# A change to a kernel

A Trainium2 kernel in Tile. Each change is traced through the code before it is run; then its result is given, and at the end why.

## The inputs

The reference program's inputs, by name, type and shape:

~~~text
x: float32 [8, 100, 1024]
ctx_2048: float32 [8, 722, 1024]
L0_attn_Wq: float32 [1024, 1024]
L0_attn_Wk: float32 [1024, 1024]
L0_attn_Wv: float32 [1024, 2048]
L0_attn_Wg: float32 [1024, 2048]
L0_attn_Wo: float32 [2048, 1024]
L0_attn_g_norm_weight: float32 [256]
L0_xattn_wq: float32 [1024, 2048]
L0_xattn_wk: float32 [1024, 512]
L0_xattn_wv: float32 [1024, 512]
L0_xattn_wo: float32 [2048, 1024]
L0_xattn_wk_ctx: float32 [1024, 512]
L0_xattn_wv_ctx: float32 [1024, 512]
L0_xattn_q_norm_w: float32 [128]
L0_xattn_k_norm_w: float32 [128]
L0_ffn_w_gate: float32 [4096, 1024]
L0_ffn_w_up: float32 [4096, 1024]
L0_ffn_w_down: float32 [1024, 4096]
~~~

## The kernel

This version passes the check below.

~~~python
import math
import concourse.bass as bass
import concourse.tile as tile
from concourse import bass_isa, mybir
from concourse.masks import make_identity
from concourse._compat import with_exitstack
F32 = mybir.dt.float32
FR = mybir.dt.float32r
AF = mybir.ActivationFunctionType
ALU = mybir.AluOpType
PSUM = bass.MemoryType.PSUM
DRAM = bass.MemoryType.DRAM
RED = bass_isa.ReduceOp
P = 128
B, T, D = 8, 100, 1024
NB = 4
N = NB * T
KT = D // P
QT = KT // 2
SC, SH = 722, 362
SN = [SH, SC - SH]
NC = 7
ORDER = (6, 5, 0, 1, 2, 3, 4)
C5 = SC - 5 * P
R6 = SC + T - 6 * P
T6 = T - R6
N6 = 4 * R6
NH1 = 8
NKV = 4
NHID = 32
GRP = 4
UNITS = NHID // 2
NE = 6
LAST = 3
CUT = 4 * T
NEG = -1.0e30
LN_EXP = "natural_log_exp_and_others"
@with_exitstack
def decoder_layer(ctx, tc, xT, cT, w1, wo1, w2, wo2, wc, w3, wd, gw, qw, kw, trig, dec, mask, out):
    nc = tc.nc
    def sbuf(name, bufs, side=None):
        return tc.tile_pool(name=name, bufs=bufs, side=side, reuse_waits="tile")
    cp = ctx.enter_context(sbuf("const", 1))
    wp = ctx.enter_context(sbuf("wp", 1))
    dr = ctx.enter_context(tc.tile_pool(name="dr", bufs=1, space=DRAM))
    ps = ctx.enter_context(tc.tile_pool(name="ps", bufs=1, space=PSUM))
    banks = {"a": 3, "s": 4, "v": 1}
    def bank(tag):
        return ps.tile([P, 512], F32, tag=tag, name=tag, bufs=banks[tag])
    def f32(ap):
        return ap.bitcast(F32)
    def bt(ap):
        return ap.rearrange("p (b t) -> p b t", b=NB)
    def split(dst, src):
        split2(dst[:, 0], dst[:, 1], src)
    def split2(hi, lo, src):
        nc.scalar.copy(hi, src)
        nc.vector.tensor_tensor(lo, src, f32(hi), ALU.subtract)
    def load_w(src):
        st = wp.tile([P, KT * P], F32, tag="wst", name="wst", bufs=3)
        nc.sync.dma_start(out=st, in_=src)
        w = wp.tile([P, 2, KT * P], FR, tag="w", name="w", bufs=4)
        split(w, st)
        return w
    def load_ws(i):
        w = wp.tile([P, 2, KT * P], FR, tag="w", name="w", bufs=4)
        nc.sync.dma_start(out=f32(w), in_=f32(wcd[i]))
        return w
    def mm3(acc, lh, ll, rh, rl, start, stop):
        nc.tensor.matmul(acc, lh, rh, start=start, stop=False)
        nc.tensor.matmul(acc, lh, rl, start=False, stop=False)
        nc.tensor.matmul(acc, ll, rh, start=False, stop=stop)
    def mmw(acc, w, k, rh, rl, start, stop):
        c = slice(k * P, (k + 1) * P)
        mm3(acc, w[:, 0, c], w[:, 1, c], rh, rl, start, stop)
    turn = [0]
    def acc_tag():
        turn[0] += 1
        return "aaasss"[turn[0] % 6]
    def proj(w, z, n=N, tag="a"):
        acc = bank(tag)[:, :n]
        for k in range(KT):
            t = z[k // QT]
            mmw(acc, w, k, t[:, 0, k % QT, :n], t[:, 1, k % QT, :n], k == 0, k == KT - 1)
        return acc
    def ln_exp():
        tc.keep_in_program_order(nc.scalar.preload_act_table_set(LN_EXP))
    def inv_root(pool, ss, eps, n=N):
        r = pool.tile([P, n], F32, tag="r0", name="r0")
        nc.scalar.activation(r, ss, AF.Ln, bias=eps)
        nc.scalar.activation(r, r, AF.Exp, scale=-0.5)
        q = pool.tile([P, n], F32, tag="r1", name="r1")
        nc.scalar.activation(q, r, AF.Square)
        nc.vector.scalar_tensor_tensor(q, ss, eps, q, ALU.add, ALU.mult)
        nc.vector.scalar_tensor_tensor(q, q, 3.0, r, ALU.subtract, ALU.mult)
        return q
    def all_red(pool, x, tag, op=RED.add):
        y = pool.tile([P, N], F32, tag=tag, name=tag)
        nc.gpsimd.partition_all_reduce(y, x, P, op)
        return y
    def rope(pool, acc, cosw, sinw, tag="t1"):
        t1 = pool.tile([P, N], F32, tag=tag, name=tag)
        t2 = pool.tile([P, N], F32, tag="t2", name="t2")
        a = bt(acc)
        h = P // 2
        nc.vector.tensor_tensor(bt(t1), a, cosw[:, None, :].to_broadcast([P, NB, T]), ALU.mult)
        nc.vector.tensor_tensor(bt(t2[0:h]), a[h:P], sinw[h:P, None, :].to_broadcast([h, NB, T]), ALU.mult)
        nc.vector.tensor_tensor(bt(t2[h:P]), a[0:h], sinw[0:h, None, :].to_broadcast([h, NB, T]), ALU.mult)
        nc.vector.tensor_tensor(t1, t1, t2, ALU.add)
        return t1
    def tokens_first(pool, acc):
        vt = pool.tile([P, N], F32, tag="vt", name="vt", bufs=1)
        nc.scalar.copy(vt, acc)
        tr = bank("s")
        for b in range(NB):
            nc.tensor.transpose(tr[0:T, b * P:(b + 1) * P], vt[:, b * T:(b + 1) * T], ident)
        return tr[0:T]
    o1d = dr.tile([NH1, P, 2, 2, 2, N], FR, name="o1d")
    qd = dr.tile([NKV, 4, P, B, 2, T], FR, name="qd")
    kd = dr.tile([NKV, P, B, 2, T], FR, name="kd")
    vd = dr.tile([NKV, T, B, 2, P], FR, name="vd")
    o2d = dr.tile([B, P, NKV, 4, 2, T], FR, name="o2d")
    zd = dr.tile([2, P, KT, N], F32, name="zd")
    zd2 = dr.tile([2, P, KT, N], F32, name="zd2")
    wcd = dr.tile([2 * NKV, P, 2, KT * P], FR, name="wcd")
    bigpool = sbuf("big", 2 * KT // QT)
    bp = bigpool.__enter__()
    def big(shape):
        return bp.tile(shape, FR, tag="big", name="big")
    ident = cp.tile([P, P], F32, name="ident")
    make_identity(nc, ident)
    onem = cp.tile([P, P], F32, name="onem")
    nc.vector.memset(onem, 1.0 / D)
    onem7 = cp.tile([P, P], F32, name="onem7")
    nc.vector.memset(onem7, 1.0 / (D - P))
    def const(v, name):
        t = cp.tile([P, 1], F32, name=name)
        nc.vector.memset(t, v)
        return t
    eps_ln = const(1e-5, "eps_ln")
    eps_o = const(256e-5, "eps_o")
    eps_k = const(128e-6, "eps_k")
    rks = []
    for i in range(2):
        rk = cp.tile([P, 6], F32, name=f"rk{i}")
        nc.vector.memset(rk, 1.0)
        rks.append(rk)
    msk = cp.tile([P, 2, T], F32, name="msk")
    wts = cp.tile([P, 4], F32, name="wts")
    gws = cp.tile([P, 2], F32, name="gws")
    kws = cp.tile([P, 1], F32, name="kws")
    tq = cp.tile([P, 2, T], F32, name="tq")
    tk = cp.tile([P, 2, T], F32, name="tk")
    def load_constants(p):
        trg = p.tile([P, 4, T], F32, name="trg", bufs=1)
        dcy = p.tile([T, NH1, T], F32, name="dcy", bufs=1)
        nc.sync.dma_start(out=trg, in_=trig)
        nc.sync.dma_start(out=dcy, in_=dec)
        nc.sync.dma_start(out=msk, in_=mask)
        nc.sync.dma_start(out=wts[:, 0:2], in_=gw)
        nc.sync.dma_start(out=wts[:, 2:3], in_=qw)
        nc.sync.dma_start(out=wts[:, 3:4], in_=kw)
        nc.vector.tensor_scalar(gws, wts[:, 0:2], -8.0, None, ALU.mult)
        nc.vector.tensor_scalar(kws, wts[:, 3:4], -0.5 * math.sqrt(P), None, ALU.mult)
        nc.vector.tensor_scalar(tq, trg[:, 2:4], wts[:, 2:3], None, ALU.mult)
        nc.vector.tensor_scalar(tk, trg[:, 2:4], wts[:, 3:4], None, ALU.mult)
        return trg, dcy
    def out_proj(half, w, load_o, res, yp, ybufs, p, make_z, dst, after=None):
        og = load_o(half)
        y = yp.tile([P, KT, N], F32, tag="y", name="y", bufs=ybufs)
        s1 = p.tile([P, N], F32, tag="s1", name="s1", bufs=2)
        first = 4 if half == 0 else 1
        for ms in [range(first)] + [[m] for m in range(first, KT)]:
            accs = [bank(("aaasaaaa", "sssaaass")[half][m])[:, :N] for m in ms]
            for c in range(2):
                for m, acc in zip(ms, accs):
                    wt = load_w(w[m, c])
                    for k in range(KT):
                        kt = c * KT + k
                        rh, rl = og(kt)
                        a = acc if len(rh.shape) == 2 else bt(acc)
                        mmw(a, wt, k, rh, rl, kt == 0, kt == 2 * KT - 1)
            for m, acc in zip(ms, accs):
                rs = yp.tile([P, N], F32, tag="rs", name="rs", bufs=2)
                nc.sync.dma_start(out=rs, in_=res[half, :, m])
                if half == 1 and m == KT - 1:
                    early = norm_early(y, s1, onem7, p, KT - 1)
                    nc.vector.tensor_tensor(rs, rs, early[0], ALU.subtract)
                nc.vector.tensor_tensor(y[:, m], acc, rs, ALU.add)
                if half == 0 or m < KT - 1:
                    add_up(s1, y, m)
        z = make_z(half)
        if half == 0:
            norm(y, s1, p, lambda m: dst[half, :, m], z)
        else:
            norm_late(y, early, p, KT - 1, lambda m: dst[half, :, m], z)
        if after is not None:
            after(half, y)
        return z
    def add_up(s1, y, m):
        if m > 0:
            nc.vector.tensor_tensor(s1, y[:, 0] if m == 1 else s1, y[:, m], ALU.add)
    def squares(y, p, ms):
        s2 = None
        for m in ms:
            sq = p.tile([P, y.shape[2]], F32, tag="sq", name="sq", bufs=2)
            nc.scalar.activation(sq, y[:, m], AF.Square)
            if s2 is None:
                s2 = sq
            else:
                s3 = p.tile([P, y.shape[2]], F32, tag="s2", name="s2", bufs=2)
                nc.vector.tensor_tensor(s3, s2, sq, ALU.add)
                s2 = s3
        return s2
    def scaled(y, r, dst, z=None):
        for m in range(KT):
            nc.vector.scalar_tensor_tensor(y[:, m], y[:, m], -0.5, r, ALU.mult, ALU.mult)
            if z is not None:
                split(z[m // QT][:, :, m % QT], y[:, m])
            nc.sync.dma_start(out=dst(m), in_=y[:, m])
    def norm(y, s1, p, dst, z=None):
        n = y.shape[2]
        mean = bank("s")[:, :n]
        nc.tensor.matmul(mean, onem, s1, start=True, stop=True)
        for m in range(KT):
            nc.vector.tensor_tensor(y[:, m], y[:, m], mean, ALU.subtract)
        var = bank("v")[:, :n]
        nc.tensor.matmul(var, onem, squares(y, p, range(KT)), start=True, stop=True)
        vs = p.tile([P, n], F32, tag="vs", name="vs")
        nc.scalar.copy(vs, var)
        r = inv_root(p, vs, eps_ln, n)
        scaled(y, r, dst, z)
    def norm_early(y, s1, ones, p, ne):
        n = y.shape[2]
        mean = bank("s")[:, :n]
        nc.tensor.matmul(mean, ones, s1, start=True, stop=True)
        for m in range(ne):
            nc.vector.tensor_tensor(y[:, m], y[:, m], mean, ALU.subtract)
        var = bank("v")[:, :n]
        nc.tensor.matmul(var, onem, squares(y, p, range(ne)), start=True, stop=False)
        return mean, var
    def norm_late(y, early, p, ne, dst, z=None):
        n = y.shape[2]
        late = range(ne, KT)
        delta = bank("s")[:, :n]
        for m in late:
            nc.tensor.matmul(delta, onem, y[:, m], start=m == ne, stop=m == KT - 1)
        for m in late:
            nc.tensor.matmul(early[1], onem, squares(y, p, [m]), start=False, stop=m == KT - 1)
        vs = p.tile([P, n], F32, tag="vs", name="vs")
        nc.scalar.activation(vs, delta, AF.Square)
        nc.vector.tensor_tensor(vs, early[1], vs, ALU.subtract)
        r = inv_root(p, vs, eps_ln, n)
        for m in range(KT):
            nc.vector.tensor_tensor(y[:, m], y[:, m], delta, ALU.subtract)
        scaled(y, r, dst, z)
    with sbuf("l1", 2) as p:
        x = []
        for half in range(2):
            z = [big([P, 2, QT, N]) for _ in range(2)]
            if half == 0:
                w0 = load_w(w1[0, 0])
            for k in range(0, KT, 2):
                xs = p.tile([P, 2, N], F32, tag="xs", name="xs", bufs=4)
                nc.sync.dma_start(out=xs, in_=xT[half, :, k:k + 2])
                for i in range(2):
                    split(z[k // QT][:, :, k % QT + i], xs[:, i])
            if half == 0:
                trg, dcy = load_constants(p)
            x.append(z)
        for h in range(NH1):
            qk = [[None, None], [None, None]]
            for i in range(2):
                w = w0 if h == 0 and i == 0 else load_w(w1[h, i])
                for half in range(2):
                    t = rope(p, proj(w, x[half]), trg[:, 2 * i], trg[:, 2 * i + 1], f"qk{i}")
                    qk[i][half] = t
            v = [[None, None], [None, None]]
            for blk in range(2):
                w = load_w(w1[h, 2 + blk])
                for half in range(2):
                    tr = tokens_first(p, proj(w, x[half]))
                    vv = p.tile([T, NB * P], F32, tag=f"v{blk}", name="vv")
                    nc.scalar.copy(vv, tr)
                    v[half][blk] = vv
            oo, sq = [[None, None], [None, None]], [[None, None], [None, None]]
            for half in range(2):
                q, k = qk[0][half], qk[1][half]
                pf = p.tile([T, NB, T], F32, tag="pf", name="pf")
                s = bt(bank("v")[0:T, :N])
                for b in range(NB):
                    e = slice(b * T, (b + 1) * T)
                    nc.tensor.matmul(s[:, b], k[:, e], q[:, e], start=True, stop=True)
                nc.vector.tensor_tensor(pf, s, dcy[:, h, None, :].to_broadcast([T, NB, T]), ALU.mult)
                for blk in range(2):
                    vv = v[half][blk]
                    ot = p.tile([P, N], F32, tag=f"ot{blk}", name="ot")
                    o = bank("s")[:, :N]
                    for b in range(NB):
                        nc.tensor.matmul(bt(o)[:, b], vv[:, b * P:(b + 1) * P], pf[:, b], start=True, stop=True)
                    nc.scalar.copy(ot, o)
                    s_ = p.tile([P, N], F32, tag=f"sq{blk}", name="sq")
                    nc.scalar.activation(s_, ot, AF.Square)
                    oo[half][blk] = ot
                    sq[half][blk] = s_
                nc.vector.tensor_tensor(sq[half][0], sq[half][0], sq[half][1], ALU.add)
            w = load_w(wc[h])
            nc.sync.dma_start(out=f32(wcd[h]), in_=f32(w))
            wg = [load_w(w1[h, 4 + blk]) for blk in range(2)]
            g = [[None, None], [None, None]]
            for half in range(2):
                for blk in range(2):
                    gs = p.tile([P, N], F32, tag=f"g{blk}", name="gs")
                    nc.scalar.activation(gs, proj(wg[blk], x[half]), AF.Silu)
                    g[half][blk] = gs
            ln_exp()
            for half in range(2):
                r = inv_root(p, all_red(p, sq[half][0], "ss"), eps_o)
                for blk in range(2):
                    t = oo[half][blk]
                    nc.vector.scalar_tensor_tensor(t, t, gws[:, blk:blk + 1], r, ALU.mult, ALU.mult)
                    nc.vector.tensor_tensor(t, t, g[half][blk], ALU.mult)
                    of = p.tile([P, 2, N], FR, tag="of", name="of")
                    split(of, t)
                    nc.sync.dma_start(out=f32(o1d[h, :, half, blk]), in_=f32(of))
    def load_o1(half):
        t = [big([P, 2, 2, 2, N]) for _ in range(4)]
        for h in range(NH1):
            nc.sync.dma_start(out=f32(t[h // 2][:, h % 2]), in_=f32(o1d[h, :, half]))
        return lambda k: (t[k // 4][:, k // 2 % 2, k % 2, 0], t[k // 4][:, k // 2 % 2, k % 2, 1])
    z1pool = sbuf("z1", 4)
    z1p = z1pool.__enter__()
    with sbuf("ln1", 1) as p:
        z1 = [out_proj(half, wo1, load_o1, xT, p, 2, p, lambda _: [z1p.tile([P, 2, QT, N], FR, tag="z", name="z")
                                                                 for _ in range(2)], zd) for half in range(2)]
    kapool = sbuf("ka", 2, "right")
    ka = kapool.__enter__()
    with sbuf("l2", 2) as p:
        for kv in range(NKV):
            for i0, i1 in ((0, 4), (4, 6)) if kv == 0 else ((0, 2), (2, 4), (4, 6)):
                ws = [load_w(w2[kv, i]) for i in range(i0, i1)]
                for half in range(2):
                    bs = slice(half * NB, (half + 1) * NB)
                    for i in range(i0, i1):
                        acc = proj(ws[i - i0], z1[half], tag=acc_tag())
                        if i == 5:
                            tr = tokens_first(p, acc).rearrange("p (b d) -> p b d", b=NB)
                            vs = p.tile([T, NB, 2, P], FR, tag="vs", name="vs", bufs=1)
                            split2(vs[:, :, 0], vs[:, :, 1], tr)
                            nc.sync.dma_start(out=f32(vd[kv, :, bs]), in_=f32(vs))
                            continue
                        sq = p.tile([P, N], F32, tag="sq", name="sq")
                        nc.scalar.activation(sq, acc, AF.Square)
                        ss = all_red(p, sq, "ss")
                        tb = tq if i < 4 else tk
                        t = rope(p, acc, tb[:, 0], tb[:, 1])
                        r = inv_root(p, ss, eps_k)
                        nc.vector.scalar_tensor_tensor(
                            t, t, -0.5 if i < 4 else -0.5 * math.sqrt(P), r, ALU.mult, ALU.mult)
                        d = p.tile([P, NB, 2, T], FR, tag="d", name="d", bufs=3)
                        split2(d[:, :, 0], d[:, :, 1], bt(t))
                        nc.sync.dma_start(out=f32(qd[kv, i, :, bs] if i < 4 else kd[kv, :, bs]), in_=f32(d))
    z1pool.__exit__(None, None, None)
    y2pool = sbuf("y2", 1)
    y2p = y2pool.__enter__()
    with sbuf("cx", 2) as p, sbuf("c1", 1) as p1:
        for b in range(B):
            cz = []
            for hf in range(2):
                n = SN[hf]
                z = [big([P, 2, QT, SH]) for _ in range(2)]
                for k in range(0, KT, 2):
                    cs = wp.tile([P, KT * P], F32, tag="wst", name="cs", bufs=3)
                    cs = cs[:, :2 * n].rearrange("p (k n) -> p k n", k=2)
                    nc.sync.dma_start(out=cs, in_=cT[b, :, k:k + 2, hf * SH:hf * SH + n])
                    split(z[k // QT][:, :, k % QT:k % QT + 2, :n], cs)
                cz.append(z)
            for kv in range(NKV):
                kall = ka.tile([P, 2, SC + T], FR, tag="kall", name="kall")
                nc.sync.dma_start(out=f32(kall[:, :, SC:]), in_=f32(kd[kv, :, b]))
                vall = p.tile([P, NC, 2, P], FR, tag="vall", name="vall")
                nc.sync.dma_start(out=f32(vall[C5:P, 5]), in_=f32(vd[kv, 0:P - C5, b]))
                nc.sync.dma_start(out=f32(vall[0:R6, 6]), in_=f32(vd[kv, P - C5:T, b]))
                q = p.tile([P, 4, 2, T], FR, tag="q", name="q")
                nc.sync.dma_start(out=f32(q).rearrange("p h l t -> p h (l t)"),
                                  in_=f32(qd[kv, :, :, b]).rearrange("h p l t -> p h (l t)"))
                wk, wv = load_ws(2 * kv), load_ws(2 * kv + 1)
                sq = ka.tile([P, SC], F32, tag="ksq", name="ksq", bufs=1)
                ss = ka.tile([P, 6 * P], F32, tag="kss", name="kss", bufs=1)
                nc.gpsimd.memset(ss[:, SC:], 1.0)
                for hf in range(2):
                    n, at = SN[hf], slice(hf * SH, hf * SH + SN[hf])
                    acc = proj(wk, cz[hf], n)
                    nc.scalar.activation(sq[:, at], acc, AF.Square)
                    nc.gpsimd.partition_all_reduce(ss[:, at], sq[:, at], P, RED.add)
                    nc.scalar.activation(kall[:, 0, at], acc, AF.Copy, scale=kws)
                    nc.vector.scalar_tensor_tensor(kall[:, 1, at], acc, kws, f32(kall[:, 0, at]), ALU.mult, ALU.subtract)
                vt = p.tile([P, SC], F32, bufs=1, tag="cvt", name="cvt")
                for hf in range(2):
                    nc.scalar.copy(vt[:, hf * SH:hf * SH + SN[hf]], proj(wv, cz[hf], SN[hf]))
                for c0, c1, rows in ((0, 3, P), (3, 5, P), (5, 6, C5)):
                    tr = bank("s")
                    for c in range(c0, c1):
                        nc.tensor.transpose(tr[0:rows, (c - c0) * P:(c - c0 + 1) * P], vt[:, c * P:c * P + rows], ident)
                    src = tr[0:rows, 0:(c1 - c0) * P].rearrange("p (c d) -> p c d", d=P)
                    split2(vall[0:rows, c0:c1, 0], vall[0:rows, c0:c1, 1], src)
                row = dr.tile([6, P], F32, tag="row", name="row", bufs=2)
                nc.sync.dma_start(out=row.rearrange("c p -> (c p)")[None, :], in_=ss[0:1])
                rr = p.tile([P, 6], F32, tag="rr", name="rr")
                with nc.allow_non_contiguous_dma("a row turned into a column"):
                    nc.sync.dma_start(out=rr, in_=row.rearrange("c p -> p c"))
                r0 = p.tile([P, 6], F32, tag="rr0", name="rr0")
                nc.scalar.activation(r0, rr, AF.Ln, bias=eps_k)
                nc.scalar.activation(r0, r0, AF.Exp, scale=-0.5)
                r1 = p.tile([P, 6], F32, tag="rr1", name="rr1")
                nc.vector.tensor_tensor(r1, r0, r0, ALU.mult)
                nc.vector.scalar_tensor_tensor(r1, rr, eps_k, r1, ALU.add, ALU.mult)
                rk = rks[kv % 2]
                nc.vector.scalar_tensor_tensor(rk[:, 0:5], r1[:, 0:5], 3.0, r0[:, 0:5], ALU.subtract, ALU.mult)
                nc.vector.scalar_tensor_tensor(rk[0:C5, 5:6], r1[0:C5, 5:6], 3.0, r0[0:C5, 5:6], ALU.subtract, ALU.mult)
                s = p1.tile([P, NC, N], F32, tag="s", name="s")
                mx = p.tile([P, N], F32, tag="mx", name="mx")
                def part(ap, c):
                    ap = bt(ap)
                    return ap[0:R6, :, T6:] if c == 6 else ap
                for j, c in enumerate(ORDER):
                    rows, n, t0 = (R6, N6, T6) if c == 6 else (P, N, 0)
                    sp = bank("s")[0:rows, :n]
                    kh, kl = (kall[:, i, c * P:c * P + rows] for i in range(2))
                    mm3(bt(sp), kh, kl, q[:, :, 0, t0:], q[:, :, 1, t0:], True, True)
                    sc = s[0:rows, j, :n]
                    if c >= 5:
                        nc.vector.scalar_tensor_tensor(
                            bt(sc), bt(sp), rk[:, 5:6] if c == 5 else 1.0,
                            msk[0:rows, c - 5, None, t0:].to_broadcast([rows, 4, T - t0]), ALU.mult, ALU.add)
                    else:
                        nc.scalar.activation(sc, sp, AF.Copy, scale=rk[:, c:c + 1])
                        nc.vector.tensor_tensor(mx, s[:, 1] if j == 2 else mx, sc, ALU.max)
                    if j == 2:
                        m6 = part(mx, 6)
                        nc.vector.tensor_tensor(m6, m6, bt(s[0:R6, 0, :N6]), ALU.max)
                mb = all_red(p, mx, "mb", RED.max)
                ph = p1.tile([P, NC, N], FR, tag="ph", name="ph")
                pl = p1.tile([P, NC, N], FR, tag="pl", name="pl")
                sm = p.tile([P, N], F32, tag="mx", name="sm")
                for j0, j1 in ((0, 1), (1, 3), (3, 5), (5, 7)):
                    if j0 == 0:
                        e = s[0:R6, 0, :N6]
                        nc.vector.tensor_tensor(bt(e), bt(e), part(mb, 6), ALU.subtract)
                        hl = ph[0:R6, 0, :N6], pl[0:R6, 0, :N6]
                    else:
                        e = s[:, j0:j1]
                        nc.vector.tensor_tensor(e, e, mb[:, None, :].to_broadcast([P, j1 - j0, N]), ALU.subtract)
                        hl = ph[:, j0:j1], pl[:, j0:j1]
                    nc.scalar.activation(e, e, AF.Exp)
                    split2(*hl, e)
                    for j in range(max(j0, 2), j1):
                        nc.vector.tensor_tensor(sm, s[:, 1] if j == 2 else sm, s[:, j], ALU.add)
                    if j0 == 1:
                        s6 = part(sm, 6)
                        nc.vector.tensor_tensor(s6, s6, bt(s[0:R6, 0, :N6]), ALU.add)
                sb = all_red(p, sm, "mb")
                ov = bank("v")[:, :N]
                for j in (1, 0, 2, 3, 4, 5, 6):
                    c = ORDER[j]
                    rows, n = (R6, N6) if c == 6 else (P, N)
                    o = bt(ov)[:, :, T6:] if c == 6 else bt(ov)
                    mm3(o, vall[0:rows, c, 0], vall[0:rows, c, 1], bt(ph[0:rows, j, :n]), bt(pl[0:rows, j, :n]),
                        j == 1, j == NC - 1)
                r = p.tile([P, N], F32, bufs=1, tag="r0", name="r0")
                nc.scalar.activation(r, sb, AF.Ln)
                nc.scalar.activation(r, r, AF.Exp, scale=-1.0)
                nc.vector.tensor_tensor(sb, sb, r, ALU.mult)
                nc.vector.scalar_tensor_tensor(r, sb, 2.0, r, ALU.subtract, ALU.mult)
                of = p.tile([P, N], F32, bufs=1, tag="ofs", name="ofs")
                nc.vector.scalar_tensor_tensor(of, ov, -1.0, r, ALU.mult, ALU.mult)
                oh = p.tile([P, 4, 2, T], FR, bufs=1, tag="oh", name="oh")
                split2(oh[:, :, 0], oh[:, :, 1], bt(of))
                nc.sync.dma_start(out=f32(o2d[b, :, kv]), in_=f32(oh))
    def load_o2(half):
        t = [big([P, NB, 4, 2, T]) for _ in range(NKV)]
        for g in range(NKV):
            nc.sync.dma_start(
                out=f32(t[g]).rearrange("p b h l t -> p b (h l t)"),
                in_=f32(o2d[half * NB:(half + 1) * NB, :, g]).rearrange("b p h l t -> p b (h l t)"))
        return lambda k: (t[k // 4][:, :, k % 4, 0], t[k // 4][:, :, k % 4, 1])
    kapool.__exit__(None, None, None)
    fp = ctx.enter_context(sbuf("fp", 1, "right"))
    z2pool = sbuf("z2", 1, "right")
    z2p = z2pool.__enter__()
    zb, ys = {}, []
    def z_tile(name):
        return z2p.tile([P, 2, QT, N], FR, tag=name, name=name)
    def temp(bufs=8):
        return fp.tile([P, N], F32, tag="s", name="s", bufs=bufs)
    zz = fp.tile([P, 2, 2, QT, N], FR, tag="y2", name="zz")
    def make_z2(half):
        if half == 0:
            return [z_tile("b11"), zz[:, 0]]
        return [zz[:, 1], z_tile("b22")]
    def mix(dst, pairs):
        for j, (a, b, op) in enumerate(pairs):
            if not isinstance(a, bass.AP):
                rs = y2p.tile([P, N], F32, tag="rs", name="rs", bufs=2)
                nc.sync.dma_start(out=rs, in_=zd2[0, :, a])
                a = rs
            t = y2p.tile([P, N], F32, tag="mix", name="mix")
            nc.vector.tensor_tensor(t, a, b, op)
            split(dst[:, :, j], t)
    def after2(half, y):
        ys.append(y)
        if half == 0:
            zb["b21-b11"] = z_tile("b21-b11")
            mix(zb["b21-b11"], [(y[:, QT + j], y[:, j], ALU.subtract) for j in range(QT)])
    def mix_all(y):
        js = range(QT)
        for name, pairs in (("b11+b22", [(j, y[:, QT + j], ALU.add) for j in js]),
                            ("b12-b22", [(y[:, j], y[:, QT + j], ALU.subtract) for j in js]),
                            ("b21+b22", [(QT + j, y[:, QT + j], ALU.add) for j in js]),
                            ("b11+b12", [(j, y[:, j], ALU.add) for j in js])):
            zb[name] = big([P, 2, QT, N])
            mix(zb[name], pairs)
    with sbuf("lnp2", 1) as p:
        z2 = [out_proj(half, wo2, load_o2, zd, y2p, 1, p, make_z2, zd2, after2) for half in range(2)]
    zb["b11"], zb["b22"] = z2[0][0], z2[1][1]
    ring = [0]
    def next_bank():
        ring[0] += 1
        return bank("aaassssv"[ring[0] % 8])[:, :N]
    H = QT * P
    def load_raw(src):
        st = wp.tile([P, KT * P], F32, tag="wst", name="wst", bufs=3)
        nc.sync.dma_start(out=st, in_=src)
        return st
    def w_pair(*ops):
        w = wp.tile([P, 2, KT * P], FR, tag="w", name="w", bufs=4)
        for c, (x, y, op, keep) in enumerate(ops):
            t = x
            if y is not None:
                t = fp.tile([P, H], F32, tag="as", name="as") if keep else x
                nc.vector.tensor_tensor(t, x, y, op)
            e = slice(c * H, (c + 1) * H)
            split2(w[:, 0, e], w[:, 1, e], t)
        return w
    def first_pair(i, part, r1=None):
        r1 = load_raw(w3[i + 1, part]) if r1 is None else r1
        a21, a22 = r1[:, :H], r1[:, H:]
        return w_pair((a21, a22, ALU.add, True), (a22, None, None, True))
    def seven(i, part, t0=None):
        r0, r1 = load_raw(w3[i, part]), load_raw(w3[i + 1, part])
        a11, a12, a21, a22 = r0[:, :H], r0[:, H:], r1[:, :H], r1[:, H:]
        t0 = first_pair(i, part, r1) if t0 is None else t0
        t1 = w_pair((a11, a22, ALU.add, True), (a11, None, None, True))
        t2 = w_pair((a12, a22, ALU.subtract, True), (a21, a11, ALU.subtract, False))
        t3 = w_pair((a11, a12, ALU.add, False))
        def prod(w, c, z):
            acc = next_bank()
            for k in range(QT):
                e = slice(c * H + k * P, c * H + (k + 1) * P)
                mm3(acc, w[:, 0, e], w[:, 1, e], zb[z][:, 0, k], zb[z][:, 1, k], k == 0, k == QT - 1)
            return acc
        def copied(acc):
            t = temp()
            nc.scalar.copy(t, acc)
            return t
        def add(t, x, y, op=ALU.add):
            nc.vector.tensor_tensor(t, x, y, op)
        s2 = copied(prod(t0, 0, "b11"))
        s4 = copied(prod(t0, 1, "b21-b11"))
        add(s2, s2, s4)
        s1 = copied(prod(t1, 0, "b11+b22"))
        add(s1, s1, s4)
        add(s4, s1, s2, ALU.subtract)
        s3 = copied(prod(t1, 1, "b12-b22"))
        add(s4, s4, s3)
        add(s1, s1, prod(t2, 0, "b21+b22"))
        add(s4, s4, prod(t2, 1, "b11+b12"))
        m5 = prod(t3, 0, "b22")
        add(s1, s1, m5, ALU.subtract)
        add(s3, s3, m5)
        return s1, s3, s2, s4
    ws = [[load_w(w3[i, part]) for part in range(2)] for i in range(2)]
    gs = []
    for half in range(2):
        for i in range(2):
            ag, au = (proj(w, z2[half], tag=acc_tag()) for w in ws[i])
            t = temp()
            nc.scalar.activation(t, ag, AF.Silu)
            nc.vector.tensor_tensor(t, t, au, ALU.mult)
            gs.append(t)
    t0s = [first_pair(2, part) for part in range(2)]
    mix_all(ys[1])
    y2pool.__exit__(None, None, None)
    with sbuf("ff", 1) as p:
        def new_hid():
            return [p.tile([P, 2, 2 * N], FR, tag="hd", name="hd", bufs=4) for _ in range(2)]
        def gate(i, t0=None):
            g = seven(i, 0, t0)
            for t in g:
                nc.scalar.activation(t, t, AF.Silu)
            return g
        def hidden(i, g, t0=None, make=new_hid):
            u = seven(i, 1, t0)
            hid = make()
            for n, (a, b) in enumerate(zip(g, u)):
                nc.vector.tensor_tensor(a, a, b, ALU.mult)
                split(hid[n // 2][:, :, n % 2 * N:(n % 2 + 1) * N], a)
            return hid
        def load_wd(u, mq):
            return load_w(wd[u, mq])
        def into_y2(ws, hid, m, a, e):
            acc = bank(acc_tag())[:, :e - a]
            for k, h in enumerate(hid):
                mmw(acc, ws[k // 2], m % QT * 2 + k % 2, h[:, 0, a:e], h[:, 1, a:e], k == 0, k == len(hid) - 1)
            nc.vector.tensor_tensor(y2[:, m, a:e], y2[:, m, a:e], acc, ALU.add)
        def down(units, hid):
            for mq in range(2):
                ws = [load_wd(u, mq) for u in units]
                for m in range(mq * QT, (mq + 1) * QT):
                    for half in range(2):
                        into_y2(ws, hid, m, half * N, (half + 1) * N)
        hid = new_hid()
        for n, t in enumerate(gs):
            split(hid[n % 2][:, :, n // 2 * N:(n // 2 + 1) * N], t)
        y2 = fp.tile([P, KT, 2 * N], F32, tag="y2", name="y2")
        for half in range(2):
            nc.sync.dma_start(out=y2[:, :, half * N:(half + 1) * N], in_=zd2[half])
        g = gate(2, t0s[0])
        hid += hidden(2, g, t0s[1])
        units = [0, 1]
        for u in range(2, UNITS - 1):
            g = gate(2 * u)
            if len(units) == 2 or u == UNITS - LAST + 1:
                down(units, hid)
                units, hid = [], []
            hid += hidden(2 * u, g)
            units.append(u)
        def last_hid():
            z2pool.__exit__(None, None, None)
            lp = ctx.enter_context(sbuf("last", 1, "right"))
            return [lp.tile([P, 2, 2 * N], FR, tag=f"hd{i}", name="hd") for i in range(2)]
        g = gate(2 * UNITS - 2)
        hid += hidden(2 * UNITS - 2, g, make=last_hid)
        units.append(UNITS - 1)
        ln_exp()
        ws = [[load_wd(u, mq) for u in units] for mq in range(2)]
        with sbuf("ln3", 2, "right") as lnp:
            ones6 = lnp.tile([P, P], F32, tag="ones6", name="ones6", bufs=1)
            nc.vector.memset(ones6, 1.0 / (NE * P))
            for a, e in ((0, CUT), (CUT, 2 * N)):
                s1 = lnp.tile([P, e - a], F32, tag="s1", name="s1", bufs=2)
                y = y2[:, :, a:e]
                for m in range(KT):
                    if a > 0 and m >= NE:
                        if m == NE:
                            early = norm_early(y, s1, ones6, lnp, NE)
                        nc.vector.tensor_tensor(y[:, m], y[:, m], early[0], ALU.subtract)
                    into_y2(ws[m // QT], hid, m, a, e)
                    if a == 0 or m < NE:
                        add_up(s1, y, m)
                if a == 0:
                    norm(y, s1, lnp, lambda m: out[:, m, a:e])
                else:
                    norm_late(y, early, lnp, NE, lambda m: out[:, m, a:e])
    bigpool.__exit__(None, None, None)
def _chunks(w, n):
    import numpy as np
    K, M = w.shape
    a = w.reshape(K // (n * P), n, P, M // P, P)
    return np.ascontiguousarray(a.transpose(3, 0, 2, 1, 4)).reshape(M // P, K // (n * P), P, n * P)
def _constants():
    import numpy as np
    inv = 1.0 / 10000.0 ** (np.arange(0, P, 2, dtype=np.float32) / np.float32(P))
    fr = np.arange(T, dtype=np.float32)[:, None] * inv.astype(np.float32)[None, :]
    cos, sin = np.cos(fr).T, np.sin(fr).T
    c = np.concatenate([cos, cos], 0)
    s = np.concatenate([sin, -sin], 0)
    sc = np.float32(P ** -0.5)
    trig = np.stack([c * sc, s * sc, c, s], 1).astype(np.float32)
    gamma = 1.0 - np.exp2(-5.0 - np.arange(NH1, dtype=np.float64))
    i = np.arange(T)
    diff = i[None, :] - i[:, None]
    d = np.where(diff[None] >= 0, np.exp2(np.log2(gamma)[:, None, None] * np.maximum(diff, 0)[None]), 0.0)
    dec = np.ascontiguousarray(d.transpose(1, 0, 2)).astype(np.float32)
    own = np.where(diff < 0, np.float32(NEG), np.float32(0.0)).astype(np.float32)
    mask = np.zeros((P, 2, T), np.float32)
    mask[C5:, 0] = own[:P - C5]
    mask[:R6, 1] = own[P - C5:]
    return trig, dec, mask
def kernel(**inputs):
    import numpy as np
    import concourse.bacc as bacc
    from concourse.bass_utils import run_bass_kernel_spmd as run
    a = {k: np.asarray(v) for k, v in inputs.items()}
    xT = a["x"].reshape(2, N, KT, P).transpose(0, 3, 2, 1)
    cT = a["ctx_2048"].reshape(B, SC, KT, P).transpose(0, 3, 2, 1)
    q, k, v, g = (_chunks(a["L0_attn_W" + c], KT)[:, 0] for c in "qkvg")
    w1 = np.concatenate([q[:, None], k[:, None], v.reshape(NH1, 2, P, -1), g.reshape(NH1, 2, P, -1)], 1)
    wo1 = _chunks(a["L0_attn_Wo"], KT)
    q, k, v = (_chunks(a["L0_xattn_w" + c], KT)[:, 0] for c in "qkv")
    w2 = np.concatenate([q.reshape(NKV, 4, P, -1), k[:, None], v[:, None]], 1)
    wo2 = _chunks(a["L0_xattn_wo"], KT)
    k, v = (_chunks(a["L0_xattn_w%s_ctx" % c], KT)[:, 0] for c in "kv")
    wc = np.stack([k, v], 1).reshape(2 * NKV, P, -1)
    g, u = (_chunks(a["L0_ffn_w_" + c].T, KT)[:, 0] for c in ("gate", "up"))
    w3 = np.stack([g, u], 1)
    wd = _chunks(a["L0_ffn_w_down"].T, 2).reshape(2, QT, UNITS, P, 2 * P).transpose(2, 0, 3, 1, 4)
    wd = wd.reshape(UNITS, 2, P, KT * P)
    gw = a["L0_attn_g_norm_weight"].reshape(2, P).T
    qw = a["L0_xattn_q_norm_w"].reshape(P, 1)
    kw = a["L0_xattn_k_norm_w"].reshape(P, 1)
    trig, dec, mask = _constants()
    ins = dict(xT=xT, cT=cT, w1=w1, wo1=wo1, w2=w2, wo2=wo2, wc=wc, w3=w3, wd=wd, gw=gw, qw=qw, kw=kw,
               trig=trig, dec=dec, mask=mask)
    nc = bacc.Bacc("TRN2", target_bir_lowering=False, num_devices=1)
    arrays, args = {}, []
    for name, arr in ins.items():
        arr = np.ascontiguousarray(arr)
        arrays["in_" + name] = arr
        args.append(nc.dram_tensor("in_" + name, arr.shape, mybir.dt.from_np(arr.dtype), kind="ExternalInput").ap())
    args.append(nc.dram_tensor("out_y", (P, KT, 2 * N), F32, kind="ExternalOutput").ap())
    with tile.TileContext(nc, schedule_with_timeline_sim=True) as tc:
        decoder_layer(tc, *args)
    r = run(nc, [arrays], core_ids=[0])
    y = np.asarray(r.results[0]["out_y"])
    return np.ascontiguousarray(y.reshape(P, KT, B, T).transpose(2, 3, 1, 0)).reshape(B, T, D)
~~~

## The check

Each version is built for the chip and then run in the instruction-level simulator with its race detector on. The run must end, and the outputs must be finite and agree with the reference within bounds. A version can fail by a data race, a semaphore race, a deadlock, NaN or inf, wrong values, a read of memory that it has not written, or a refusal by the build. The simulator fills memory that was never written with NaN and refuses most reads of bytes that still belong to an earlier tile. Tile gives a tile its slot at its first write; tiles of one tag take their slots in the order in which the code first writes them, while other ready work may be reordered; a deadlock over slots is found when the kernel is built.

## Change 1, to the kernel above

~~~diff
--- before.py
+++ after.py
@@ -56,10 +56,11 @@
     def split2(hi, lo, src):
         nc.scalar.copy(hi, src)
         nc.vector.tensor_tensor(lo, src, f32(hi), ALU.subtract)
-    def load_w(src):
+    def load_w(src, w=None):
         st = wp.tile([P, KT * P], F32, tag="wst", name="wst", bufs=3)
         nc.sync.dma_start(out=st, in_=src)
-        w = wp.tile([P, 2, KT * P], FR, tag="w", name="w", bufs=4)
+        if w is None:
+            w = wp.tile([P, 2, KT * P], FR, tag="w", name="w", bufs=4)
         split(w, st)
         return w
     def load_ws(i):
@@ -606,8 +607,8 @@
                 nc.vector.tensor_tensor(a, a, b, ALU.mult)
                 split(hid[n // 2][:, :, n % 2 * N:(n % 2 + 1) * N], a)
             return hid
-        def load_wd(u, mq):
-            return load_w(wd[u, mq])
+        def load_wd(u, mq, w=None):
+            return load_w(wd[u, mq], w)
         def into_y2(ws, hid, m, a, e):
             acc = bank(acc_tag())[:, :e - a]
             for k, h in enumerate(hid):
@@ -630,7 +631,7 @@
         units = [0, 1]
         for u in range(2, UNITS - 1):
             g = gate(2 * u)
-            if len(units) == 2 or u == UNITS - LAST + 1:
+            if len(units) == 2 or u == UNITS - LAST:
                 down(units, hid)
                 units, hid = [], []
             hid += hidden(2 * u, g)
@@ -643,7 +644,7 @@
         hid += hidden(2 * UNITS - 2, g, make=last_hid)
         units.append(UNITS - 1)
         ln_exp()
-        ws = [[load_wd(u, mq) for u in units] for mq in range(2)]
+        ws = [[load_wd(u, 0) for u in units], [load_wd(u, 1, big([P, 2, QT * N])[:, :, :KT * P]) for u in units]]
         with sbuf("ln3", 2, "right") as lnp:
             ones6 = lnp.tile([P, P], F32, tag="ones6", name="ones6", bufs=1)
             nc.vector.memset(ones6, 1.0 / (NE * P))
~~~

### Trace

1. Hunks in order.
   - `load_w(src, w=None)`: the `w`-tag tile is made only if none is given. `wst` staging and `split(w, st)` stay.
   - `load_wd(u, mq, w=None)`: passes `w` through.
   - Flush condition: `u == UNITS - LAST + 1` (14) becomes `u == UNITS - LAST` (13). It touches `units`, `hid`, tag `hd`, and the `acc_tag` turn.
   - Final `ws`: mq 0 loads into tag `w`. mq 1 loads into slices of tag `big`, shape `[P, 2, 1600]` cut to 1024 columns.

2. The unit loop before the change: at u=2 `len(units) == 2`, so `down([0,1])` runs and `units` becomes [2]. u=3 makes [2,3], and every even u flushes. At u=14, [12,13] is flushed, leaving [14], then [14,15]. After the change, u=2 to 12 are the same, and u=12 flushes [10,11] and leaves [12]. At u=13 the new condition holds, so `down([12], hid)` runs and `units` becomes [13]. At u=14 the length is 1 and 14 is not 13, so there is no flush: [13,14]. Then `units.append(UNITS - 1)` gives [13,14,15]. Each of 0..15 is consumed exactly once.

3. Does `hid` match `units`? At u=13, `hid` holds the 2 tiles of unit 12. `down` builds one weight tile per mq, and `ws[k // 2]` for k=0,1 is `ws[0]`. At the end `hid` has 2+2+2 = 6 tiles, k // 2 reaches 2, and `ws[0]` and `ws[1]` both have 3 entries. The chunk index `m % QT * 2 + k % 2` is at most 7, so columns end at 1024. Start is at k=0 and stop at k=5, inside one accumulation group. All agree.

4. Are four `hd` slots enough? Units 10 and 11 fill four slots, freed by `down` at u=12. Unit 12 takes two and unit 13 the other two. Unit 14 needs the two of unit 12, and their last readers are the matmuls of `down([12])`, coded before `hidden(26, g)`. So the slots free without depending on any later write. Unit 15 comes from `last_hid`, tags `hd0` and `hd1`, outside the `hd` tag. Units 13, 14 and 15 are thus alive together in 4+2 tiles. Had unit 12 not been flushed alone at 13, the count would not fit; line `if len(units) == 2 or u == UNITS - LAST` closes this.

5. Does the order gate, down, hidden at u=13 overload other tags? `g` holds 4 of 8 `temp` slots, as at each even u. `seven` takes at most 4 more (s2, s4, s1, s3). `down([12])` takes one `w` tile per mq, against two in the other flushes. No shortage.

6. The `big` tag: `sbuf("big", 2 * KT // QT)` gives 4 slots. Slot size is the largest tile: `[P, 2, QT, N]` is 2·4·400·4 = 12800 B. The new tile is 2·1600·4 = 12800 B, so the pool does not grow and every other pool keeps its size. The slice `:KT*P` takes 1024 of 1600 columns, in bounds.

7. Who owns the four `big` slots at that point? The last four are made in `mix_all`: "b11+b22", "b12-b22", "b21+b22", "b11+b12". They are read in every `seven`, the last being `seven(30, 1)` within `hidden(2 * UNITS - 2, ...)`, coded before `ws`. Nothing after it reads `zb`. The three new tiles each take their slot at the ScalarE copy of `split2`, which must wait for the matmuls reading the old tile. Tile tracks that as a release over all accessors, so no unordered overwrite arises.

8. Can the waiting copies form a cycle? The final loads use `wst` with 3 buffers. mq 0 stages three tiles, copied into `w`; mq 1 stages three more, which may sit full until `seven(30, 1)` finishes its products. Those products need `r0`, `r1` (also `wst`), but these are first written earlier in the code, hence ahead in the tag's order. The `w` tag gets only 3 final tiles, waiting on t0..t3 of the last `seven`, all coded earlier. Every wait points backwards.

9. Is each `big` byte read also written? `split(w, st)` writes `dst[:, 0]` and `dst[:, 1]`, each `[P, 1024]` from `st` `[P, 1024]`. `mmw` reads `w[:, 0, c]` and `w[:, 1, c]` with c up to 1024. Columns 1024 to 1599 are never read. The hi half is written as `FR` by ScalarE and the lo half by VectorE, both in SBUF, the same dtypes as a `w` tile. The row step of the two halves differs (1600 against 1024), but each operand is one contiguous 128-column run with partitions from dim 0. It is legal for TensorE's stationary side.

10. Pool lifetimes: `bigpool.__exit__` stands after the `ff` block and therefore after the last `into_y2`. `z2pool.__exit__` in `last_hid` runs after `seven(30, 1)`, since `make()` follows `u = seven(...)`; b11, b22 and b21-b11 are not read later. That stays as before.

11. PSUM: does the extra `down` disturb banks? It adds 16 `acc_tag` turns, shifting the phase by 4 of 6. In the tail, `norm_early` holds one `s` bank and the `v` bank, and `norm_late` takes another `s`. Each `into_y2` bank is released by its own add, so any phase leaves 3 `a` and at least 2 `s` banks. The open group in `v` shares its bank with no other group, because two live tiles never share a bank. The Trainium skill's PSUM page says a second first-matmul in one bank × quadrant clears the bits of an open group; here no such pair exists. `acc` is 400 fp32 columns, under the 512 of one bank.

12. Values: units 13 and 14 now accumulate in PSUM with 15 instead of through `y2` adds. Only fp32 rounding order differs, far below a reasonable bound.

13. Weighing: no fault turned up. The riskiest new access is the ScalarE copy into a recycled `big` slot while the last Strassen products may still read it. It is closed by `hid += hidden(2 * UNITS - 2, g, make=last_hid)` standing before `ws`, with the slot release tied to those readers. The second risk, `hd` capacity, is closed by the flush at 13. The forecast is that the version passes.

Verdict before the run: it passes the check (chance of passing: 91 in 100).

### Result

The version passed the check.

## Why change 1 passed

A near version deadlocked:

~~~text
DeadlockException: Deadlock detected!
Tile w_23787 (needed by I-23788, InstTensorCopy from kernel.py::57) is waiting for a slot of tag 'w' (without tag= or offset=, a tile's tag is its name) of pool 'wp' (bufs=4); all of that tag's slots are held by w_23767, w_23772, w_23777, w_23782.
Tile a_24098 (needed by I-24099, InstMatmult from kernel.py::70) is waiting for a slot of tag 'a' (without tag= or offset=, a tile's tag is its name) of pool 'ps' (bufs=3); all of that tag's slots are held by a_23905, a_23926, a_23947.
If the tiles on a line above must be live at the same time, raise bufs= for their tag or give some of them another tag.
[cut]
~~~

From that version to this one:

~~~diff
--- before.py
+++ after.py
@@ -57,8 +57,9 @@
         nc.scalar.copy(hi, src)
         nc.vector.tensor_tensor(lo, src, f32(hi), ALU.subtract)
-    def load_w(src):
+    def load_w(src, w=None):
         st = wp.tile([P, KT * P], F32, tag="wst", name="wst", bufs=3)
         nc.sync.dma_start(out=st, in_=src)
-        w = wp.tile([P, 2, KT * P], FR, tag="w", name="w", bufs=4)
+        if w is None:
+            w = wp.tile([P, 2, KT * P], FR, tag="w", name="w", bufs=4)
         split(w, st)
         return w
@@ -607,6 +608,6 @@
                 split(hid[n // 2][:, :, n % 2 * N:(n % 2 + 1) * N], a)
             return hid
-        def load_wd(u, mq):
-            return load_w(wd[u, mq])
+        def load_wd(u, mq, w=None):
+            return load_w(wd[u, mq], w)
         def into_y2(ws, hid, m, a, e):
             acc = bank(acc_tag())[:, :e - a]
@@ -644,5 +645,5 @@
         units.append(UNITS - 1)
         ln_exp()
-        ws = [[load_wd(u, mq) for u in units] for mq in range(2)]
+        ws = [[load_wd(u, 0) for u in units], [load_wd(u, 1, big([P, 2, QT * N])[:, :, :KT * P]) for u in units]]
         with sbuf("ln3", 2, "right") as lnp:
             ones6 = lnp.tile([P, P], F32, tag="ones6", name="ones6", bufs=1)
~~~

The riskiest place is the final `ws`, because `units` ends as [13, 14, 15]. That needs three `load_wd` tiles for each of two mq, six in all. None of mq 0's three can be dropped early: the pass `(0, CUT)` reads `ws[0]` and then `ws[1]`, and the pass `(CUT, 2 * N)` reads `ws[0]` again. All six are therefore live together.

Tag `w` has `bufs=4`. The near version drew all six from it. Its message shows `w_23787` waiting while `w_23767`, `w_23772`, `w_23777` and `w_23782` hold every slot; likely these are the three mq 0 tiles and the first mq 1 tile. The waiting `a_24098` behind `a_23905`, `a_23926` and `a_23947` is likely a consequence, since those sums need weights that never arrive; the message does not say so.

Here `big([P, 2, QT * N])[:, :, :KT * P]` puts mq 1's three tiles into `big`, leaving three in `w`. `big` has 4 slots of 12800 B, and the new tile is 2·1600·4 = 12800 B. Its old `zb` tiles were last read in `seven(30, 1)`, coded before. In the kernel before the change, `units` ended as [14, 15], so four tiles fitted. The rule on slots comes from the message and the code's `bufs`.

The trace in hindsight. The forecast was right. Steps 6 to 8 decided it, but step 8 says only that "the `w` tag gets only 3 final tiles"; it never states that six tiles are live at once, the fault the near version shows.

Step 4, "Had unit 12 not been flushed alone at 13, the count would not fit", is false: `len(units) == 2` would flush [12, 13] at 14, as before. Step 13 repeats it as "closed by the flush at 13".

Step 11, "It adds 16 `acc_tag` turns", is false: `down` runs 7 times before and after, so 0 turns are added.

Step 12, "Units 13 and 14 now accumulate in PSUM with 15 instead", is false for 14, which already did so.

The pass settles the `big` slot and bank doubts in the simulator; a chip run is not run.

To carry over. When a change lengthens a list of weight tiles that a second pass rereads, count the tiles live at once against the tag's `bufs`, and for any moved to another tag check that the old tiles there have had their last read.
